# A change to a kernel

A Trainium2 kernel in Tile for eight cores. Each change is traced through the code before it is run; then its result is given, and at the end why.

## The inputs

From the reference program:

~~~python
kernel_name = 'mk_seq_postln_d1_jaxref_r4_19c1e3'
~~~

The reference program's inputs, by name, type and shape, before any split over the cores:

~~~text
L0_attn_x: bfloat16 [4, 1024, 512]
L0_attn_w_qkv: bfloat16 [512, 6144]
L0_attn_w_o: bfloat16 [2048, 512]
L0_ffn_router_w: bfloat16 [32, 512]
L0_ffn_e_bias: bfloat16 [32]
L0_ffn_W_gate: bfloat16 [32, 512, 256]
L0_ffn_W_up: bfloat16 [32, 512, 256]
L0_ffn_W_down: bfloat16 [32, 256, 512]
L0_ffn_shared_gate: bfloat16 [512, 512]
L0_ffn_shared_up: bfloat16 [512, 512]
L0_ffn_shared_down: bfloat16 [512, 512]
~~~

## The kernel

This version passes the check below. Parts that the changes do not touch are left out, as marked.

~~~python
import numpy as np
import ml_dtypes
import concourse.bass as bass
import concourse.tile as tile
from concourse import mybir
_N_CORES = 8
F32 = mybir.dt.float32
BF = mybir.dt.bfloat16
I32 = mybir.dt.int32
U32 = mybir.dt.uint32
ALU = mybir.AluOpType
ACT = mybir.ActivationFunctionType
AX = mybir.AxisListType
GROUPS = [list(range(8))]
ALL8 = ("core_a", "core_b", "hbm")
B, S, D = 4, 1024, 512
NH, DH = 16, 128
E, K, I = 32, 4, 256
CAP = 160
# ... lines 20 to 30 left out
def _consts():
# ... lines 32 to 36 left out
    pb, pj, pr = t // 32, (t % 32) // 8, t % 8
    blk = pb * 8 + pr
# ... lines 39 to 70 left out
class _Sched:
    def __init__(self, caps):
# ... lines 73 to 82 stand in the diff
    def run(self, gens):
        n = len(gens)
        live, end, req = list(range(n)), [self.now] * n, [None] * n
        def step(i):
            self.now = end[i]
# ... lines 88 to 94 left out
        while live:
            best = None
            moved = False
            for i in list(live):
# ... lines 99 to 106 left out
                names, dur, gap = r
# ... lines 108 to 110 left out
                if best is None or key < best[0] - 0.05:
                    best = (key, i, e, dur, st)
# ... lines 113 to 115 left out
            key, i, e, dur, st = best
            t = max(t, key)
            end[i] = self.eng[e] = st + dur
            self.picked = e
            step(i)
def _seq(*parts):
    for p in parts:
        if callable(p):
            p = p()
        if p is not None:
            yield from p
def _until(cond):
    while not cond():
        yield cond
def kernel(tc: tile.TileContext, ins: dict, outs: list) -> None:
# ... lines 131 to 140 left out
    x1_dram = nc.dram_tensor("x1_all", [B * S, D], BF)
    y_dram = [nc.dram_tensor(f"y_all{i}", [E * CAP, D], BF) for i in range(3)]
    from contextlib import ExitStack
    with ExitStack() as st:
# ... lines 145 to 150 left out
        psO = st.enter_context(tc.tile_pool(name="psO", bufs=1, space=bass.MemoryType.PSUM))
        psM = st.enter_context(tc.tile_pool(name="psM", bufs=2, space=bass.MemoryType.PSUM))
        def pipeline(slow):
# ... lines 154 to 158 left out
            xn0 = big.tile([128, 8, D], BF, name="xn", tag="xn", bufs=2)
# ... lines 160 to 166 left out
            xown = keep.tile([128, B, D], BF, name="xown")
# ... lines 168 to 173 left out
            wo_sb = wp.tile([128, 16, D], BF, name="wo_sb")
# ... lines 175 to 177 left out
            rwn = big.tile([32, D], BF, name="rwn", tag="pr", bufs=8)
# ... lines 179 to 199 left out
            def load_router():
                yield from sc.get("pm")
                yield "P", 0.3, 0.0
                ps = psM.tile([128, 4, 32], BF, name="pm")
                for c in range(4):
                    nc.tensor.transpose(ps[:, c, :], rwn[:, c * 128:(c + 1) * 128], ident[:32, :32])
                yield "V", 0.2, 0.2
                nc.vector.tensor_copy(rwT[:], ps[:])
                sc.put("pm")
            def load_T(w, name, dst):
# ... lines 210 to 213 left out
                for dk in range(4):
                    yield from sc.get("pm")
                    yield "P", 0.45, 6.0 if dk == 0 else 0.0
                    p = psM.tile([128, 512], BF, name="pm")
# ... lines 218 to 223 left out
                dst.append(t)
            wd_sb = wp.tile([128, 4, 2, 512], BF, name="wd_sb")
            def load_experts():
                yield from sc.get("wvx")
                wgu = big.tile([128, 2, 4, 4, 256], BF, name="wgu", tag="wvx", bufs=1)
                wg_sb, wu_sb = wgu[:, 0], wgu[:, 1]
                for j in range(4):
                    nc.sync.dma_start(out=wg_sb[:, j], in_=wg[j].rearrange("(c p) i -> p c i", p=128))
                    nc.sync.dma_start(out=wu_sb[:, j], in_=wu[j].rearrange("(c p) i -> p c i", p=128))
                    nc.sync.dma_start(out=wd_sb[:, j], in_=wd[j].rearrange("(c p) d -> p c d", p=128))
                wexp.extend((wg_sb, wu_sb))
            carry = [keep.tile([32, 1], F32, name=f"carry{b}") for b in range(B + 1)]
# ... lines 236 to 242 left out
            def transpose_x0():
                xT = xTs[0]
                for n in range(8):
                    yield from sc.get("pm")
                    yield "P", 0.45, 0.0
                    p = psM.tile([128, 512], BF, name="pm")
# ... lines 249 to 253 left out
            xoT = keep.tile([128, B, 4, 128], BF, name="xoT")
            def transpose_own():
                for b in range(B):
                    yield from sc.get("pm")
                    yield "P", 0.45, 0.0
                    p = psM.tile([128, 512], BF, name="pm")
# ... lines 260 to 264 left out
            def gather_xT(b):
                yield from sc.get("xT")
                yield "G", 0.1, 0.3
                xT = big.tile([128, 8, 4, 128], BF, name="xT", bufs=2)
                xTs.append(xT)
                with tc.collective(replica_groups=GROUPS, stream="x", shared_outs=[xT[:]], sems=1) as cc:
                    (s,) = cc.sems
                    inc = cc.remote_dma_broadcast_einops(xT[:], xoT[:, b], remote_sem=s, repeat="R p c f -> S p R c f")
                    cc.wait_inc(s, inc, acquire=[xT[:]])
            vT = big.tile([128, B, 2, 8, 128], F32, name="vT", bufs=1)
            def project_v():
                for c16 in range(16):
                    r, h = c16 // 2, c16 % 2
                    yield from sc.get("pm")
                    for c in range(4):
                        if c % 2 == 0:
                            yield "P", 0.53, 0.0
                        if c == 0:
                            p = psM.tile([128, 512], F32, name="pm")
                        nc.tensor.matmul(p[:].rearrange("p (b t) -> p b t", b=B), wv_sb[:, c, c16 * 128:(c16 + 1) * 128],
                                         xoT[:, :, c, :], start=(c == 0), stop=(c == 3))
                    yield "VA", 0.6, 0.2
                    ev()(vT[:, :, h, r, :], p[:].rearrange("p (b t) -> p b t", b=B))
                    sc.put("pm")
                sc.put("wvx")
                done.add("v")
            qks = {}
            def project(b):
                xT = xTs[b]
                qks[b] = {}
                for h in range(2):
                    for s2 in (1, 0):
                        yield from sc.get("qk")
                        t = qks[b][h, s2] = big.tile([128, S], BF, name="qk", bufs=8)
                        for half in range(2):
                            yield from sc.get("pm")
                            for c in range(4):
                                if c % 2 == 0:
                                    yield "P", 0.53, (2.9 if b and h == 0 and s2 and not half and c == 0 else 0.0)
                                if c == 0:
                                    p = psM.tile([128, 512], F32, name="pm")
                                nc.tensor.matmul(p[:].rearrange("p (r t) -> p r t", r=4),
                                                 wq_sb[:, c, s2, h * 128:(h + 1) * 128],
                                                 xT[:, half * 4:(half + 1) * 4, c, :], start=(c == 0), stop=(c == 3))
                            yield "VA", 0.6, 0.2
                            ev()(t[:, half * 512:(half + 1) * 512], p[:])
                            sc.put("pm")
                    done.add(("qk", b, h))
                sc.put("xT")
            def scores(b, h, qt):
                p = psS.tile([128, S], F32, name="S")
                for half in range(2):
                    nc.tensor.matmul(p[:, half * 512:(half + 1) * 512], qks[b][h, 0][:, qt * 128:(qt + 1) * 128],
# ... lines 318 to 323 stand in the diff
                rs = sm.tile([128, 2, 8], F32, name="rsum")
                rb = sm.tile([128, 2, 8], BF, name="rb")
# ... lines 326 to 338 stand in the diff
                    with nc.allow_low_precision(reason="the reciprocal row sums are matmul operands"):
                        nc.vector.reciprocal(rb[:, h, qt:qt + 1], rs[:, h, qt:qt + 1])
                steps = [(h, qt) for h in range(2) for qt in range(8)]
                LAG = 3
                for i, (h, qt) in enumerate(steps):
                    if qt == 0:
                        yield from _until(lambda: ("qk", b, h) in done)
                        yield from sc.get("cps") if h == 0 else ()
                    yield "P", 0.75, 0.7
# ... lines 348 to 351 left out
                    if slow:
                        m = sm.tile([128, 1], F32, name="slow_m")
                        nc.vector.reduce_max(m[:], p[:], axis=AX.X)
# ... lines 355 to 359 left out
                    sc.eng["A"] = max(sc.eng["A"], sc.now) + 1.1
# ... lines 361 to 364 left out
                for i in range(LAG):
                    yield "P", 0.25, 0.9
# ... lines 367 to 370 left out
                sc.put("cps")
            def count_safe(b):
# ... lines 373 to 386 left out
                accs.append(acc)
            def exchange_c(b):
                yield from _until(lambda: b in rsums)
                c4 = c4s[b]
                yield from sc.get("pm")
                yield "P", 0.4, 0.8
                p = psM.tile([4, 8, 128], BF, name="pm")
# ... lines 394 to 396 left out
                cs = sm.tile([4, 8, 128], BF, name="csend", bufs=1)
                nc.vector.tensor_copy(cs[:, 0:4], p[:, 0:4])
                nc.scalar.copy(cs[:, 4:8], p[:, 4:8])
                sc.put("pm")
                yield "G", 0.05, 0.3
                crecv = sm.tile([4, 8, 128], BF, name="crecv")
                with tc.collective(replica_groups=GROUPS, stream="c", shared_outs=[crecv[:]], sems=1) as cc:
                    (s,) = cc.sems
# ... lines 405 to 418 stand in the diff
                    (s,) = cc.sems
                    inc = cc.remote_dma_broadcast_einops(frecv[:], fs[:], remote_sem=s, rearrange="R p S f -> S p R f")
                    cc.wait_inc(s, inc, acquire=[frecv[:]])
                flags.append(frecv)
            def layernorm_stats(t):
# ... lines 424 to 442 left out
                yield "V", 0.2, 0.0
                rs = sm.tile([128, 1], F32, name="bnrs", bufs=4)
# ... lines 445 to 451 stand in the diff
                yield from sc.get("pa")
                pa = psO.tile([128, 512], F32, name="pa")
                for i in range(5):
# ... lines 455 to 461 stand in the diff
                        nc.vector.tensor_tensor(vc[h][:, half * 4:(half + 1) * 4, :], p[:], vT[:, b, h, half * 4:(half + 1) * 4, :], op=ALU.mult)
                        sc.put("pm")
                    if i >= 1:
                        yield "P", 1.1, 0.2 if i == 4 else 0.0
                        h, half = (i - 1) // 2, (i - 1) % 2
                        for r in range(half * 4, half * 4 + 4):
# ... lines 468 to 473 stand in the diff
                sc.put("pa")
# ... lines 475 to 478 left out
                x1h = sm.tile([128, D], BF, name="x1h")
                nc.scalar.activation(x1h[:], t[:], ACT.Identity, bias=nmr[:], scale=rs[:])
# ... lines 481 to 486 stand in the diff
                yield from sc.get("pm")
                yield "P", 0.8, 0.2
                p = psM.tile([128, 8, 128], BF, name="pm")
# ... lines 490 to 495 left out
                nc.vector.tensor_copy(x1T[:], p[:, 0:4, :])
# ... lines 497 to 511 stand in the diff
                nc.vector.reciprocal(sc0[:], ex[:])
# ... lines 513 to 520 left out
                nc.vector.reduce_max(gs[:], pr6[:], axis=AX.X)
# ... lines 522 to 530 left out
                nc.vector.reduce_sum(gm[:], g3[:], axis=AX.X)
# ... lines 532 to 538 left out
                nc.vector.max_index(mi[:], m8[:], mk[:])
# ... lines 540 to 558 stand in the diff
                tk["ei"] = ei
# ... lines 560 to 562 left out
                nc.vector.reduce_sum(w4[:], ow[:], axis=AX.X)
                yield "V", 0.7, 0.0
                wsum = sm.tile([128, 1], F32, name="r_ws")
                nc.vector.reduce_sum(wsum[:], w4[:], axis=AX.X)
# ... lines 567 to 569 left out
                wk = keep.tile([128, 4], F32, name=f"wk{b}")
# ... lines 571 to 585 stand in the diff
                tk = tks[b]
                sgT, suT, sdT = shT
# ... lines 588 to 590 left out
                for ik in range(4):
                    yield from sc.get("pm")
                    yield "P", 0.55, 0.0
                    pg = psM.tile([128, 2, 128], F32, name="pm")
                    for c in range(4):
                        nc.tensor.matmul(pg[:, 0, :], sgT[:, c, ik * 128:(ik + 1) * 128], x1T[:, c, :], start=(c == 0), stop=(c == 3))
                    for c in range(4):
                        nc.tensor.matmul(pg[:, 1, :], suT[:, c, ik * 128:(ik + 1) * 128], x1T[:, c, :], start=(c == 0), stop=(c == 3))
                    yield "A", 0.3, 0.2
                    th = sm.tile([128, 128], F32, name="sh_th", bufs=1)
                    nc.scalar.activation(th[:], pg[:, 0, :], ACT.Tanh, scale=0.5)
                    yield "V", 0.45, 0.2
                    tg = sm.tile([128, 128], F32, name="sh_tg", bufs=1)
                    nc.vector.scalar_tensor_tensor(tg[:], th[:], 1.0, pg[:, 0, :], op0=ALU.add, op1=ALU.mult)
                    nc.vector.scalar_tensor_tensor(h[:, ik, :], tg[:], 0.5, pg[:, 1, :], op0=ALU.mult, op1=ALU.mult)
                    sc.put("pm")
                yield from sc.get("pm")
                yield "P", 1.1, 0.2
                pd = psM.tile([128, 512], F32, name="pm")
# ... lines 610 to 615 left out
                done.add(("sh", b))
# ... lines 617 to 629 left out
            def rows(b):
                yield from _until(lambda: b in placed and (b == 0 or "row" in tks[b - 1]))
                tk, call = tks[b], calls[b]
# ... lines 633 to 635 left out
                pf = sm.tile([32, 1], F32, name="p_pf")
                tot = sm.tile([32, 1], F32, name="p_tot")
                nc.vector.tensor_tensor(tmp[:], cnt, ltm[:], op=ALU.mult)
                nc.vector.reduce_sum(pf[:], tmp[:], axis=AX.X)
                nc.vector.tensor_tensor(pf[:], pf[:], carry[b][:], op=ALU.add)
                nc.vector.reduce_sum(tot[:], cnt, axis=AX.X)
                yield "V", 0.5, 0.0
                nc.vector.tensor_tensor(carry[b + 1][:], tot[:], carry[b][:], op=ALU.add)
                nc.vector.tensor_scalar(pf[:], pf[:], 200.0, None, op0=ALU.min)
                dg = sm.tile([32, 32], BF, name="p_dg")
                nc.vector.tensor_scalar(dg[:], ident[:32, :32], pf[:], None, op0=ALU.mult)
                compact = b >= 2 and not slow
                if compact:
                    yield "V", 0.3, 0.0
                    st = sm.tile([32, 1], F32, name="p_st", bufs=1)
# ... lines 651 to 681 stand in the diff
                if compact:
                    nc.tensor.matmul(pp[:, 32:64], ones32[:], dg2[:], start=True, stop=True)
                yield "V", 0.45, 0.2
                pm = sm.tile([128, 4, 32], F32, name="p_pm", bufs=1)
                nc.vector.tensor_tensor(pm[:], tk["oh"][:], pp[:, 0:32].unsqueeze(1).broadcast_to([128, 4, 32]), op=ALU.mult)
                p4 = sm.tile([128, 4], F32, name="p_p4")
                nc.vector.reduce_sum(p4[:], pm[:], axis=AX.X)
# ... lines 689 to 692 left out
                if compact:
                    ob = sm.tile([128, 32], F32, name="p_ob", bufs=1)
                    nc.vector.tensor_tensor(ob[:], pp[:, 32:64], cbase[:], op=ALU.add)
                    nc.vector.tensor_tensor(pm[:], tk["oh"][:], ob[:].unsqueeze(1).broadcast_to([128, 4, 32]), op=ALU.mult)
                    nc.vector.reduce_sum(rowf[:], pm[:], axis=AX.X)
# ... lines 698 to 704 stand in the diff
                nc.vector.tensor_copy(row[:], rowf[:])
                nc.vector.tensor_scalar(row[:], row[:], 0, E * CAP - 1, op0=ALU.max, op1=ALU.min)
                tk["wv"], tk["row"] = wv, row
            def experts(batches, ydst):
                yield from _until(lambda: batches[-1] in placed and len(wexp) == 2)
                wg_sb, wu_sb = wexp
# ... lines 711 to 724 stand in the diff
                nc.vector.tensor_scalar(dp[lo:hi, 0:128], dtab[lo:hi, :], ex[lo:hi], 200.0, op0=ALU.add, op1=ALU.min)
# ... lines 726 to 731 left out
                nc.vector.scalar_tensor_tensor(ohs[lo:hi], stab[lo:hi], en[lo:hi], ge[lo:hi], op0=ALU.is_lt, op1=ALU.mult)
# ... lines 733 to 759 stand in the diff
                    yield "VA", 0.45, 0.2
                    ev()(xgT[:, :, i * 128:(i + 1) * 128], pt[:].rearrange("p (c t) -> p c t", c=4))
                    sc.put("pm")
                for j in range(4):
                    yield from sc.get("S")
                    yield from sc.get("pr", 1)
                    yield "P", 0.7, 0.2 if j == 0 else 0.0
                    sl = slice(j * CAP, (j + 1) * CAP)
                    p = psS.tile([128, 2, 512], F32, name="S")
                    pG = p[:, 0, 0:2 * CAP].rearrange("p (i s) -> p i s", i=2)
                    pU = p[:, 1, 0:2 * CAP].rearrange("p (i s) -> p i s", i=2)
                    for u, (w, pp) in enumerate(((wg_sb, pG), (wu_sb, pU))):
                        for it in range(2):
                            for c in range(4):
                                nc.tensor.matmul(pp[:, it, :], w[:, j, c, it * 128:(it + 1) * 128], xgT[:, c, sl], start=(c == 0), stop=(c == 3))
                        if u == 0:
                            yield "P", 0.7, 0.0
                    sc.eng["A"] = max(sc.eng["A"], sc.now) + 0.4
# ... lines 778 to 786 left out
                    ysb = big.tile([80, 2, D], BF, name="ysb", tag="qk", bufs=8)
                    for c in range(2):
                        yield from sc.get("pm")
                        yield "P", 0.55, 0.2
                        py = psM.tile([80, D], F32, name="pm")
                        for it in range(2):
                            nc.tensor.matmul(py[:], hh[:, it, c * 80:(c + 1) * 80], wd_sb[:, j, it, :], start=(it == 0), stop=(it == 1))
                        yield "VA", 0.55, 0.2
                        sc.put("pm")
                        ev()(ysb[:, c, :], py[:])
# ... lines 797 to 816 stand in the diff
                nc.vector.tensor_tensor(en[lo:hi], pe[lo:hi], dtab[lo:hi, 127:128], op=ALU.add)
                ex = sm.tile([128, 1], F32, name="e_ex")
# ... lines 819 to 828 stand in the diff
                nc.vector.tensor_copy(cs[lo:hi], pc[lo:hi])
                ce = sm.tile([128, 1], F32, name="e_ce", bufs=1)
                nc.vector.tensor_tensor(ce[lo:hi], pc[lo:hi], ln[lo:hi], op=ALU.add)
                ge = sm.tile([128, 128], BF, name="e_ge1", bufs=1)
# ... lines 833 to 846 stand in the diff
                ct = sm.tile([128, 1], F32, name="e_ct")
                nc.vector.tensor_scalar(le[:], pg[:, 0:128], pidx[:], None, op0=ALU.is_le, op1=ALU.add, accum_out=ct[:])
# ... lines 849 to 858 stand in the diff
                yield from sc.get("pm")
                yield "P", 0.3, 0.0
                pk = psM.tile([128, 4, 128], F32, name="pm")
# ... lines 862 to 868 left out
                yield "P", 0.45, max(0.0, gt - sc.now)
                pt = psM.tile([128, 512], BF, name="pm")
                for c in range(4):
                    nc.tensor.transpose(pt[:, c * 128:(c + 1) * 128], xg[:, c * 128:(c + 1) * 128], ident[:])
                yield "V", 0.4, 0.2
# ... lines 874 to 882 stand in the diff
                        nc.tensor.matmul(py[:], hs[j][:, it, :], wd_sb[:, j, it, :], start=(j == 0 and it == 0), stop=(j == 3 and it == 1))
                for j in range(4):
                    yield from sc.get("S")
                    yield "P", 1.1, 0.2 if j == 0 else 0.0
                    p = psS.tile([128, 2, 4, 128], F32, name="S")
# ... lines 888 to 894 left out
                    sc.eng["A"] = max(sc.eng["A"], sc.now) + 0.4
                    if j > 0:
                        yield "P", 0.53, 0.0
# ... lines 898 to 904 left out
                    hs.append(hh)
                    sc.put("S")
                yield "P", 0.53, 0.2
                down(3)
                sc.put("pr", 3)
# ... lines 910 to 930 stand in the diff
                    yg = big.tile([128, D], BF, name="yg", tag="qk", bufs=8)
                    nc.gpsimd.indirect_dma_start(out=yg[:], out_offset=None, in_=ysrc[:, :],
                                                 in_offset=bass.IndirectOffsetOnAxis(ap=tk["row"][:, k:k + 1], axis=0))
                    ygs.append(yg)
                    nc.scalar.activation(dw[:, k], ident[:], ACT.Copy, scale=tk["wv"][:, k:k + 1])
                yield from _until(lambda: ("sh", b) in done)
                yield from sc.get("pm")
                yield "P", 1.1, max(0.0, gt - sc.now)
                pa = psM.tile([128, D], F32, name="pm")
                for k in range(4):
                    nc.tensor.matmul(pa[:], dw[:, k], ygs[k][:], start=(k == 0), stop=(k == 3))
                sc.put("qk", 4)
                sc.put("pr", 1)
                yield from sc.get("pr", 2)
                yield "V", 0.65, 0.2
                t2 = big.tile([128, D], F32, name="tsum2", tag="pr", bufs=8)
                nc.vector.tensor_tensor(t2[:], pa[:], tk["x1s"][:], op=ALU.add)
                sc.put("pm")
                mv, rs = yield from layernorm_stats(t2[:])
                yield "V", 0.4, 0.0
                y = big.tile([128, D], BF, name="yfin", tag="pr", bufs=8)
                nc.vector.tensor_scalar(y[:], t2[:], mv[:, 0:1], rs[:], op0=ALU.subtract, op1=ALU.mult)
                sc.put("pr", 2)
                yield from sc.get("xT")
                yield "G", 0.05, 0.2
                every = big.tile([128, 8, D], BF, name="every", tag="xT", bufs=2)
                with tc.collective(replica_groups=GROUPS, stream="o", shared_outs=[every[:]], sems=1) as cc:
                    (s,) = cc.sems
# ... lines 959 to 966 stand in the diff
            eng = {mybir.EngineType.PE, mybir.EngineType.Activation, mybir.EngineType.DVE, mybir.EngineType.Pool}
            def new_slots(b, ydst):
                return experts([b], ydst) if slow else experts_last(b, ydst)
            def free(tag):
                sc.put(tag)
            def attend_all():
                for b in range(B):
                    yield from attend(b)
                sc.caps["pr"] = 8
            def chain(b):
                return _seq(exchange_c(b), tokens(b))
            def full_experts():
                return _seq(load_T(sg, "sgT", shT), load_T(su, "suT", shT), load_T(sd, "sdT", shT), experts([0, 1], y_dram[0]))
            def safe():
                for b in range(B):
                    yield from _until(lambda: b in rsums)
                    yield from count_safe(b)
                yield from _until(lambda: 3 in placed)
                yield from exchange_flags()
            with tc.manual_schedule(engines=eng):
# ... lines 987 to 996 stand in the diff
                fl = sm.tile([1, 1], F32, name="fl")
                nc.vector.reduce_sum(fl[:], frecv[0:1, :, 0], axis=AX.X)
                for b in range(2, B):
                    if "over" in tks[b]:
                        nc.vector.tensor_tensor(fl[:], fl[:], tks[b]["over"][:], op=ALU.add)
                flag = sm.tile([1, 1], I32, name="flag")
                nc.vector.tensor_copy(flag[:], fl[:])
            return flag
        flag = pipeline(False)
# ... lines 1006 to 1008 left out
~~~

## The check

Each version is built for the chip and then run in the instruction-level simulator with its race detector on. The run must end, and the outputs must be finite and agree with the reference within bounds. A version can fail by a data race, a semaphore race, a deadlock, NaN or inf, wrong values, a read of memory that it has not written, or a refusal by the build. The simulator fills memory that was never written with NaN and refuses most reads of bytes that still belong to an earlier tile. Tile gives a tile its slot at its first write; tiles of one tag take their slots in the order in which the code first writes them, while other ready work may be reordered; a deadlock over slots is found when the kernel is built.

## Change 1, to the kernel above

~~~diff
--- before.py
+++ after.py
@@ -73,10 +73,21 @@
         self.caps, self.used = dict(caps), {k: 0 for k in caps}
         self.eng = dict(P=0.0, V=0.0, A=0.0, G=0.0)
         self.now = 0.0
+        self.dma = 0.0
+        self.slots = [0, 1]
+    def xfer(self, dur):
+        self.dma = max(self.dma, self.now + 0.6) + dur
+        return self.dma + 0.7
     def get(self, tag, n=1):
         while self.used[tag] + n > self.caps[tag]:
             yield lambda: self.used[tag] + n <= self.caps[tag]
         self.used[tag] += n
+    def get_slot(self):
+        while not self.slots:
+            yield lambda: bool(self.slots)
+        return self.slots.pop()
+    def put_slot(self, slot):
+        self.slots.append(slot)
     def put(self, tag, n=1):
         self.used[tag] -= n
         assert self.used[tag] >= 0, tag
@@ -318,6 +329,10 @@
                                      qks[b][h, 1][:, half * 512:(half + 1) * 512], start=True, stop=True)
                 return p
             accs = []
+            bank = psO.tile([128, 512], F32, name="bank")
+            def small_ps(slot, p, n):
+                o = 128 + 144 * slot
+                return bank[:p, o:o + n]
             c4s, rsums = {}, {}
             def attend(b):
                 c4 = c4s[b] = big.tile([128, 8, 4], BF, name="c4", bufs=2)
@@ -326,13 +341,13 @@
                 prs, cps = {}, {}
                 def colsum(h, qt):
                     if qt == 0:
-                        cps[h] = psO.tile([128, 8, 8], F32, name="cps")
+                        cps[h] = bank[:, 64 * h:64 * h + 64].rearrange("p (q k) -> p q k", q=8)
                     for kt in range(8):
                         nc.tensor.matmul(cps[h][:, qt, kt:kt + 1], prs[h, qt][:, kt * 128:(kt + 1) * 128],
                                          rb[:, h, qt:qt + 1], start=True, stop=True)
                     if qt == 7:
                         cs = sm.tile([128, 8], F32, name="cs")
-                        nc.vector.reduce_sum(cs[:], cps[h][:].rearrange("p q k -> p k q"), axis=AX.X)
+                        nc.vector.reduce_sum(cs[:], cps[h].rearrange("p q k -> p k q"), axis=AX.X)
                         nc.vector.tensor_copy(c4[:, :, h], cs[:])
                         nc.vector.tensor_tensor(c4[:, :, 2 + h], cs[:], c4[:, :, h], op=ALU.subtract)
                 def recip(h, qt):
@@ -405,14 +420,15 @@
                     inc = cc.remote_dma_broadcast_einops(crecv[:], cs[:], remote_sem=s, rearrange="R p S f -> S p R f")
                     cc.wait_inc(s, inc, acquire=[crecv[:]])
                 crs[b] = crecv
+                ct[b] = sc.xfer(0.2) + 0.6
             def exchange_flags():
-                yield from sc.get("pm")
+                slot = yield from sc.get_slot()
                 yield "P", 0.1, 0.5
-                pf = psM.tile([4, 1], F32, name="pm")
+                pf = small_ps(slot, 4, 1)
                 nc.tensor.matmul(pf[:], accs[3][:], ones1[:], start=True, stop=True)
                 fs = sm.tile([4, 8, 8], BF, name="fsend", bufs=1)
                 nc.vector.tensor_scalar(fs[:], pf[:].unsqueeze(2).broadcast_to([4, 8, 8]), 2048.0 * B - 0.5, None, op0=ALU.is_lt)
-                sc.put("pm")
+                sc.put_slot(slot)
                 yield "G", 0.1, 0.5
                 frecv = sm.tile([4, 8, 8], BF, name="frecv", bufs=1)
                 with tc.collective(replica_groups=GROUPS, stream="c", shared_outs=[frecv[:]], sems=1) as cc:
@@ -445,7 +461,7 @@
                 nc.vector.tensor_scalar(rs[:], y[:], RS_C, None, op0=ALU.mult)
                 return mv, rs
             def tokens(b):
-                yield from _until(lambda: b in crs and "v" in done and (b == 0 or b - 1 in tks) and (b < 2 or "row" in tks[b - 2]))
+                yield from _until(lambda: b in crs and "v" in done)
                 crecv = crs[b]
                 yield from sc.get("pr", 2)
                 vc = [big.tile([128, 8, 128], BF, name="vc", tag="pr", bufs=8) for _ in range(2)]
@@ -455,7 +471,7 @@
                     if i < 4:
                         h, half = i // 2, i % 2
                         yield from sc.get("pm")
-                        yield "P", 0.27, 2.3 if i == 0 else 0.0
+                        yield "P", 0.27, max(0.0, ct[b] - sc.now) if i == 0 else 0.0
                         p = psM.tile([128, 4, 128], F32, name="pm")
                         nc.tensor.matmul(p[:], hsel[:, h, :], crecv[:, half * 4:(half + 1) * 4, :], start=True, stop=True)
                         yield "V", 0.65, 0.2
@@ -468,6 +484,7 @@
                             nc.tensor.matmul(pa[:], vc[h][:, r, :], wo_sb[:, 2 * r + h, :],
                                              start=(i == 1 and r == 0), stop=(i == 4 and r == 7))
                 sc.put("pr", 2)
+                yield from _until(lambda: (b == 0 or b - 1 in placed) and (b < 2 or "row" in tks[b - 2]))
                 yield "V", 0.65, 0.3
                 t = sm.tile([128, D], F32, name="tsum", bufs=1)
                 nc.vector.tensor_tensor(t[:], pa[:], xown[:, b, :], op=ALU.add)
@@ -481,6 +498,7 @@
                 x1 = keep.tile([128, D], F32, name=f"x1s{b}")
                 nc.vector.tensor_scalar(x1[:], t[:], mv[:, 0:1], rs[:], op0=ALU.subtract, op1=ALU.mult)
                 exchange_x1(b, dict(x1h=x1h))
+                x1t[b] = sc.xfer(2.9)
                 yield "V", 0.55, 0.35
                 x1l = sm.tile([128, D], BF, name="x1l", bufs=1)
                 nc.vector.tensor_tensor(x1l[:], x1[:], x1h[:], op=ALU.subtract)
@@ -497,15 +515,15 @@
                 x1lT = sm.tile([128, 4, 128], BF, name="x1lT", bufs=1)
                 nc.scalar.copy(x1lT[:], p[:, 4:8, :])
                 sc.put("pm")
-                yield from sc.get("pm")
+                slot = yield from sc.get_slot()
                 yield "P", 0.3, 0.3
-                pl = psM.tile([128, 32], F32, name="pm")
+                pl = small_ps(slot, 128, 32)
                 for c in range(8):
                     nc.tensor.matmul(pl[:], (x1T if c < 4 else x1lT)[:, c % 4, :], rwT[:, c % 4, :], start=(c == 0), stop=(c == 7))
                 yield "A", 0.25, 0.2
                 ex = sm.tile([128, 32], F32, name="r_ex")
                 nc.scalar.activation(ex[:], pl[:], ACT.Exp, scale=-1.0)
-                sc.put("pm")
+                sc.put_slot(slot)
                 yield "V", 1.6, 0.25
                 nc.vector.tensor_scalar(ex[:], ex[:], 1.0, None, op0=ALU.add)
                 sc0 = sm.tile([128, 32], F32, name="r_sc0")
@@ -540,19 +558,19 @@
                 oh = keep.tile([128, 4, 32], BF, name=f"oh{b}")
                 nc.vector.tensor_tensor(oh[:], iota32[:].unsqueeze(1).broadcast_to([128, 4, 32]),
                                         mi[:, 0:4].unsqueeze(2).broadcast_to([128, 4, 32]), op=ALU.is_equal)
-                yield from sc.get("pm")
+                slot = yield from sc.get_slot()
                 yield "P", 0.25, 0.2
-                pc = psM.tile([32, 128], F32, name="pm")
+                pc = small_ps(slot, 32, 128)
                 for k in range(4):
                     nc.tensor.matmul(pc[:], oh[:, k, :], upper[:], start=(k == 0), stop=(k == 3))
                 yield "V", 0.2, 0.2
                 cT = sm.tile([32, 128], BF, name="cT")
                 nc.vector.tensor_copy(cT[:], pc[:])
-                sc.put("pm")
+                sc.put_slot(slot)
                 yield "G", 0.05, 0.2
                 tk = tks[b] = dict(x1h=x1h, cT=cT, oh=oh, x1s=x1, x1T=x1T)
                 calls[b] = exchange_tok(b, tk)
-                sent = sc.now
+                sent = sc.xfer(0.3)
                 yield "V", 0.65, 0.0
                 ei = keep.tile([128, 4], F32, name=f"ei{b}")
                 nc.vector.tensor_copy(ei[:], mi[:, 0:4])
@@ -571,15 +589,15 @@
                 nc.vector.tensor_scalar(wk[:], w4[:], wr[:], 2.5, op0=ALU.mult, op1=ALU.mult)
                 tk["wk"] = wk
                 call = calls[b]
-                yield from sc.get("pm")
-                yield "P", 0.4, max(0.0, sent + 2.6 - sc.now)
-                p = psM.tile([128, 128], F32, name="pm")
+                slot = yield from sc.get_slot()
+                yield "P", 0.4, max(0.0, sent + 0.6 - sc.now)
+                p = small_ps(slot, 128, 128)
                 for r in range(8):
                     nc.tensor.matmul(p[32 * b:32 * b + 32, :], sel[:, r, :], call[:, r, :], start=(r == 0), stop=(r == 7),
                                      tile_position=(0, 32 * b))
                 yield "V", 0.2, 0.2
                 nc.vector.tensor_copy(dtab[32 * b:32 * b + 32, :], p[32 * b:32 * b + 32, :])
-                sc.put("pm")
+                sc.put_slot(slot)
                 placed.add(b)
             def shared(b):
                 yield from _until(lambda: b in placed and len(shT) == 3)
@@ -651,31 +669,31 @@
                     nc.vector.tensor_scalar(st[:], carry[b][:], float(CAP), None, op0=ALU.min)
                     new = sm.tile([32, 1], BF, name="p_new", bufs=1)
                     nc.vector.scalar_tensor_tensor(new[:], carry[b + 1][:], float(CAP), st[:], op0=ALU.min, op1=ALU.subtract)
-                    yield from sc.get("pm")
+                    slot = yield from sc.get_slot()
                     yield "P", 0.1, 0.2
-                    pb = psM.tile([32, 1], F32, name="pm")
+                    pb = small_ps(slot, 32, 1)
                     nc.tensor.matmul(pb[:], slte[:], new[:], start=True, stop=True)
                     yield "V", 0.6, 0.2
                     off = sm.tile([32, 1], F32, name="p_off", bufs=1)
                     nc.vector.tensor_tensor(off[:], pb[:], st[:], op=ALU.subtract)
                     ov = sm.tile([32, 1], F32, name="p_ov", bufs=1)
                     nc.vector.tensor_tensor(ov[:], pb[:], new[:], op=ALU.add)
-                    sc.put("pm")
+                    sc.put_slot(slot)
                     ovb = sm.tile([32, 1], BF, name="p_ovb", bufs=1)
                     nc.vector.tensor_scalar(ovb[:], ov[:], 128.5, None, op0=ALU.is_gt)
                     dg2 = sm.tile([32, 32], BF, name="p_dg2", bufs=1)
                     nc.vector.tensor_scalar(dg2[:], ident[:32, :32], off[:], None, op0=ALU.mult)
-                    yield from sc.get("pm")
+                    slot = yield from sc.get_slot()
                     yield "P", 0.1, 0.2
-                    po = psM.tile([1, 1], F32, name="pm")
+                    po = small_ps(slot, 1, 1)
                     nc.tensor.matmul(po[:], ovb[:], ones32[:, 0:1], start=True, stop=True)
                     yield "V", 0.15, 0.2
                     tk["over"] = sm.tile([1, 1], F32, name="p_over")
                     nc.vector.tensor_copy(tk["over"][:], po[:])
-                    sc.put("pm")
-                yield from sc.get("pm")
+                    sc.put_slot(slot)
+                slot = yield from sc.get_slot()
                 yield "P", 0.35, 0.2
-                pp = psM.tile([128, 64], F32, name="pm")
+                pp = small_ps(slot, 128, 64)
                 for k in range(4):
                     nc.tensor.matmul(pp[:, 0:32], upper[:], tk["oh"][:, k, :], start=(k == 0), stop=False)
                 nc.tensor.matmul(pp[:, 0:32], ones32[:], dg[:], start=False, stop=True)
@@ -698,7 +716,7 @@
                     nc.vector.tensor_tensor(rowf[:], rowf[:], p4[:], op=ALU.add)
                 else:
                     nc.vector.scalar_tensor_tensor(rowf[:], tk["ei"][:], float(CAP), p4[:], op0=ALU.mult, op1=ALU.add)
-                sc.put("pm")
+                sc.put_slot(slot)
                 yield "V", 0.5, 0.0
                 nc.vector.tensor_scalar(rowf[:], rowf[:], -1.0, float(E * CAP - 1), op0=ALU.add, op1=ALU.min)
                 row = keep.tile([128, 4], I32, name=f"row{b}")
@@ -711,14 +729,14 @@
                 lo, hi = 32 * batches[0], 32 * (batches[-1] + 1)
                 yield from sc.get("xn", 2)
                 yield from sc.get("pr", 1)
-                yield from sc.get("pm")
+                slot = yield from sc.get_slot()
                 yield "P", 0.1, 0.2
-                pe = psM.tile([128, 1], F32, name="pm")
+                pe = small_ps(slot, 128, 1)
                 nc.tensor.matmul(pe[:hi, :], tri[:hi, :hi], dtab[:hi, 127:128], start=True, stop=True)
                 yield "V", 0.8, 0.2
                 ex = sm.tile([128, 1], F32, name="e_ex")
                 nc.vector.tensor_copy(ex[lo:hi], pe[lo:hi])
-                sc.put("pm")
+                sc.put_slot(slot)
                 en = sm.tile([128, 1], F32, name="e_en")
                 nc.vector.tensor_tensor(en[lo:hi], ex[lo:hi], dtab[lo:hi, 127:128], op=ALU.add)
                 dp = sm.tile([128, 129], BF, name="e_dp")
@@ -733,27 +751,28 @@
                 idx = sm.tile([128, 5], I32, name="e_idx")
                 xg = big.tile([128, 5, D], BF, name="xg", tag="xn", bufs=2)
                 for i in range(5):
-                    yield from sc.get("pm")
+                    slot = yield from sc.get_slot()
                     yield "P", 0.15, 0.2 if i == 0 else 0.0
-                    pg = psM.tile([128, 132], F32, name="pm")
+                    pg = small_ps(slot, 128, 132)
                     nc.tensor.matmul(pg[:, 0:129], ohs[lo:hi, i * 128:(i + 1) * 128], dp[lo:hi, :], start=True, stop=True)
                     yield "V", 0.45, 0.2
                     le = sm.tile([128, 128], F32, name="e_le", bufs=1)
                     ct = sm.tile([128, 1], F32, name="e_ct")
                     nc.vector.tensor_scalar(le[:], pg[:, 0:128], sval[:, i:i + 1], None, op0=ALU.is_le, op1=ALU.add, accum_out=ct[:])
                     nc.vector.tensor_tensor(idx[:, i:i + 1], ct[:], pg[:, 128:129], op=ALU.add)
-                    sc.put("pm")
+                    sc.put_slot(slot)
                 yield "V", 0.1, 0.0
                 sc.put("pr", 1)
                 nc.vector.tensor_scalar(idx[:], idx[:], 0, B * S - 1, op0=ALU.max, op1=ALU.min)
-                yield "G", 0.7, 0.2
+                yield "G", 0.7, max(0.2, x1t[batches[-1]] - sc.now)
+                gt = [sc.xfer(0.8) + 1.2 for i in range(5)]
                 for i in range(5):
                     nc.gpsimd.indirect_dma_start(out=xg[:, i, :], out_offset=None, in_=x1_dram[:, :],
                                                  in_offset=bass.IndirectOffsetOnAxis(ap=idx[:, i:i + 1], axis=0))
                 xgT = big.tile([128, 4, 640], BF, name="xgT", tag="xn", bufs=2)
                 for i in range(5):
                     yield from sc.get("pm")
-                    yield "P", 0.45, 2.5 if i == 0 else 0.0
+                    yield "P", 0.45, max(0.0, gt[i] - sc.now)
                     pt = psM.tile([128, 512], BF, name="pm")
                     for c in range(4):
                         nc.tensor.transpose(pt[:, c * 128:(c + 1) * 128], xg[:, i, c * 128:(c + 1) * 128], ident[:])
@@ -797,20 +816,21 @@
                     sc.put("pr", 1)
                     yield "G", 0.05, 0.3
                     sc.put("qk")
+                    arr = sc.xfer(3.6)
                     yv = ydst[:, :].rearrange("(r j c p) d -> j p r c d", r=8, j=4, p=80)[j]
                     with tc.collective(replica_groups=GROUPS, stream="y", shared_outs=[yv], sems=1) as cc:
                         (s,) = cc.sems
                         inc = cc.remote_dma_broadcast_einops(yv, ysb[:], remote_sem=s, repeat="R p c f -> S p R c f")
                         cc.wait_inc(s, inc, acquire=[yv])
                 sc.put("xn", 2)
-                ready[id(ydst)] = sc.now + 5.0
+                ready[id(ydst)] = arr
             def experts_last(b, ydst):
                 yield from _until(lambda: b in placed and len(wexp) == 2)
                 wg_sb, wu_sb = wexp
                 lo, hi = 32 * b, 32 * b + 32
-                yield from sc.get("pm")
+                slot = yield from sc.get_slot()
                 yield "P", 0.1, 0.2
-                pe = psM.tile([128, 1], F32, name="pm")
+                pe = small_ps(slot, 128, 1)
                 nc.tensor.matmul(pe[:hi, :], tri[:hi, :hi], dtab[:hi, 127:128], start=True, stop=True)
                 yield "V", 0.5, 0.2
                 en = sm.tile([128, 1], F32, name="e_en")
@@ -819,10 +839,10 @@
                 nc.vector.tensor_scalar(ex[lo:hi], pe[lo:hi], float(CAP), None, op0=ALU.min)
                 ln = sm.tile([128, 1], BF, name="e_ln", bufs=1)
                 nc.vector.scalar_tensor_tensor(ln[lo:hi], en[lo:hi], float(CAP), ex[lo:hi], op0=ALU.min, op1=ALU.subtract)
-                sc.put("pm")
-                yield from sc.get("pm")
+                sc.put_slot(slot)
+                slot = yield from sc.get_slot()
                 yield "P", 0.1, 0.2
-                pc = psM.tile([128, 1], F32, name="pm")
+                pc = small_ps(slot, 128, 1)
                 nc.tensor.matmul(pc[:], slt[lo:hi, :], ln[lo:hi, :], start=True, stop=True)
                 yield "V", 0.9, 0.2
                 cs = sm.tile([128, 1], F32, name="e_cs", bufs=1)
@@ -833,14 +853,14 @@
                 nc.vector.tensor_scalar(ge[lo:hi], iota128[lo:hi], cs[lo:hi], None, op0=ALU.is_ge)
                 oh = sm.tile([128, 128], BF, name="e_oh1", bufs=1)
                 nc.vector.scalar_tensor_tensor(oh[lo:hi], iota128[lo:hi], ce[lo:hi], ge[lo:hi], op0=ALU.is_lt, op1=ALU.mult)
-                sc.put("pm")
+                sc.put_slot(slot)
                 yield "V", 0.3, 0.0
                 dp = sm.tile([128, 129], BF, name="e_dp")
                 nc.vector.tensor_scalar(dp[lo:hi, 0:128], dtab[lo:hi, :], cs[lo:hi], 255.0, op0=ALU.add, op1=ALU.min)
                 nc.vector.tensor_copy(dp[lo:hi, 128:129], basec[lo:hi])
-                yield from sc.get("pm")
+                slot = yield from sc.get_slot()
                 yield "P", 0.15, 0.2
-                pg = psM.tile([128, 132], F32, name="pm")
+                pg = small_ps(slot, 128, 132)
                 nc.tensor.matmul(pg[:, 0:129], oh[lo:hi, :], dp[lo:hi, :], start=True, stop=True)
                 yield "V", 0.6, 0.2
                 le = sm.tile([128, 128], F32, name="e_le", bufs=1)
@@ -849,10 +869,10 @@
                 idx = sm.tile([128, 1], I32, name="e_idx1", bufs=1)
                 nc.vector.tensor_tensor(idx[:], ct[:], pg[:, 128:129], op=ALU.add)
                 nc.vector.tensor_scalar(idx[:], idx[:], 0, B * S - 1, op0=ALU.max, op1=ALU.min)
-                sc.put("pm")
+                sc.put_slot(slot)
                 yield from sc.get("pr", 3)
-                yield "G", 0.15, 0.2
-                gt = sc.now + 2.2
+                yield "G", 0.15, max(0.2, x1t[b] - sc.now)
+                gt = sc.xfer(0.4) + 1.2
                 xg = big.tile([128, D], BF, name="xg1", tag="pr", bufs=8)
                 nc.gpsimd.indirect_dma_start(out=xg[:], out_offset=None, in_=x1_dram[:, :],
                                              in_offset=bass.IndirectOffsetOnAxis(ap=idx[:, 0:1], axis=0))
@@ -874,9 +894,8 @@
                 sc.put("pm")
                 xgT = big.tile([128, 4, 128], BF, name="xgT1", tag="pr", bufs=8)
                 nc.vector.tensor_copy(xgT[:], pt[:].rearrange("p (c t) -> p c t", c=4))
-                tag = "cps" if b == B - 1 else "pa"
-                yield from sc.get(tag)
-                py = psO.tile([128, D], F32, name=tag)
+                yield from sc.get("pa")
+                py = psO.tile([128, D], F32, name="pa")
                 hs = []
                 def down(j):
                     for it in range(2):
@@ -910,21 +929,21 @@
                 yield "V", 0.65, 0.2
                 ysb = sm.tile([128, D], BF, name="ysb1", bufs=1)
                 nc.vector.tensor_copy(ysb[:], py[:])
-                sc.put(tag)
+                sc.put("pa")
                 yield "G", 0.05, 0.2
                 yv = ydst[0:1024, :].rearrange("(r p) d -> p r d", r=8)
                 with tc.collective(replica_groups=GROUPS, stream="y", shared_outs=[yv], sems=1) as cc:
                     (s,) = cc.sems
                     inc = cc.remote_dma_broadcast_einops(yv, ysb[:], remote_sem=s, repeat="R p f -> S p R f")
                     cc.wait_inc(s, inc, acquire=[yv])
-                ready[id(ydst)] = sc.now + 4.0
+                ready[id(ydst)] = sc.xfer(2.9)
             def finish(b, ysrc):
                 yield from _until(lambda: id(ysrc) in ready and b in tks and "row" in tks[b] and ("qk", 3, 1) in done)
                 tk = tks[b]
                 yield from sc.get("qk", 4)
                 yield from sc.get("pr", 1)
                 yield "G", 0.5, max(0.0, ready[id(ysrc)] - sc.now)
-                gt = sc.now + 2.5
+                gt = sc.xfer(1.8) + 1.2
                 ygs = []
                 dw = big.tile([128, 4, 128], BF, name="dw", tag="pr", bufs=8)
                 for k in range(4):
@@ -959,8 +978,10 @@
                     inc = cc.remote_dma_broadcast_einops(every[:], y[:], remote_sem=s, repeat="R p f -> S p R f")
                     cc.wait_inc(s, inc, acquire=[every[:]])
                 nc.sync.dma_start(out=out[b].rearrange("(r p) d -> p r d", p=128), in_=every[:])
+                sc.xfer(2.9)
+                sc.xfer(3.2)
                 sc.put("xT")
-            tks, crs, calls, shT, wexp, flags = {}, {}, {}, [], [], []
+            tks, crs, calls, shT, wexp, flags, ct, x1t = {}, {}, {}, [], [], [], {}, {}
             placed, ready, done = set(), {}, set()
             sc = _Sched(dict(pm=2, S=1, pr=4, qk=8, xn=2, xT=2, pa=1, cps=1, wvx=1))
             sc.used.update(xn=1, xT=1, wvx=1)
@@ -987,10 +1008,11 @@
                 sc.run([_seq(transpose_x0(), lambda: free("xn"), project(0), transpose_own(), gather_xT(1))])
                 ys = [y_dram[0], y_dram[0], y_dram[1], y_dram[2]]
                 sc.run([
-                    attend_all(), chain(0), chain(1), chain(2), chain(3), new_slots(3, y_dram[2]), rows(3), finish(3, ys[3]),
-                    _seq(lambda: project(1), project_v(), load_router(), gather_xT(2), load_experts(), lambda: project(2),
+                    chain(0), chain(1), chain(2), chain(3), new_slots(3, y_dram[2]), rows(0), rows(1), full_experts(), attend_all(),
+                    rows(3), finish(3, ys[3]),
+                    _seq(load_router(), project_v(), lambda: project(1), gather_xT(2), load_experts(), lambda: project(2),
                          gather_xT(3), lambda: project(3)),
-                    full_experts(), new_slots(2, y_dram[1]), rows(0), rows(1), rows(2),
+                    new_slots(2, y_dram[1]), rows(2),
                     _seq(*[shared(b) for b in range(B)]), finish(0, ys[0]), finish(1, ys[1]), finish(2, ys[2]), safe(),
                 ])
                 frecv = flags[0]
~~~

### Trace

1. Hunks in order.
   - `_Sched` gains `dma`, `slots=[0,1]`, `xfer`, `get_slot` and `put_slot`. All are Python bookkeeping for issue order.
   - `bank` is a `[128,512]` F32 tile in `psO`, with `small_ps` views at columns 128 and 272.
   - `cps[h]` becomes columns 64h..64h+63 of `bank`.
   - `pf`, `pl`, `pc`, the dtab `p`, `pb`, `po`, `pp`, `pe` and `pg` move from tag `pm` to bank slots.
   - `ct`, `x1t`, `sent`, `gt`, `arr` and `ready` are timing numbers.
   - The wait in `tokens` is split, with the second half after the `pa` matmuls.
   - `experts_last` always uses `pa`.
   - The generator list is reordered.

2. Space. `bank` is 512 × 4 = 2048 bytes, exactly one bank. The `psO` tags were `cps` (one bank) and `pa` (one bank). They are now `bank` and `pa`, and `py` under name `cps` is gone. The bank count does not change.

3. Column ranges. `cps[0]` is 0..63 and `cps[1]` is 64..127. `o = 128 + 144 * slot` gives 128..271 and 272..415. The widest request is 132: 128..259 and 272..403. Nothing overlaps, the last column is below 512, and every offset is a multiple of four bytes.

4. New names. `ct` and `x1t` are created in the line with `tks, crs, calls`, before `sc.run`. `experts` and `experts_last` assign `ct = sm.tile(...)`, which is local to them. Neither reads the dictionary `ct`. `exchange_c` and `tokens` only subscript it on the printed lines. `ct[b]` is set directly after `crs[b]` with no yield between, so `tokens(b)`, released by `b in crs`, finds it. `x1t[b]` is written before `placed.add(b)`, and both expert functions wait on `placed`. `arr` is set in each of the four trips of `j` before its use.

5. Are slots always returned? Each `get_slot` on the printed lines has one `put_slot` on the same path. `rows(2)` with `compact` takes and returns one for `pb`, one for `po`, then one for `pp`; `rows(0)` takes only the `pp` one. `experts` cycles one slot five times. No printed holder asks for another slot or tag before returning its own, so slots cannot form a cycle.

6. Do accumulation groups mix in the shared bank? The Trainium skill's PSUM page says `first_mm` clears the bits of the whole bank in the written quadrants, so a second group opening inside an unfinished one would break it. `pl` issues c = 0..7 after one yield with none inside. `pc` issues four, dtab eight, and `pp` four plus the `ones32` product. Then `pp[:, 32:64]` starts after the first group stopped. `colsum` columns are each start and stop. The PE engine is in the manual schedule, so traced order holds there and each group is contiguous. Clearing leaves finished data untouched.

7. Reads of bytes never written. `pg` is read at 0:128 and 128:129; the matmul writes 0:129. `pe[lo:hi]` lies inside `[:hi]`. For b = 3 the dtab product writes partitions 96..127 and reads only those. `cps[h]` has all 64 columns written by qt, kt = 0..7 before the sum at qt 7. These close.

8. Does VectorE or ScalarE now meet PE on one bank? A slot 0 reader such as `nc.vector.tensor_copy(cT[:], pc[:])` can be traced near a slot 1 matmul, or near `colsum`. All are views of the single tile `bank`. Tile orders any same-bank pair of two engines inside one tensor, so PE and readers take turns. WAR of `cps[0]` for batch b+1 against the sum of batch b is covered the same way.

9. The exception is two PE writes from different row tiles. `nc.tensor.matmul(pc[:], slt[lo:hi, :], ln[lo:hi, :], ...)` in `experts_last(2)` contracts partitions 64..95, and for b = 3 it contracts 96..127. `pb` in `rows(2)` contracts 32 rows of `slte` against the 32 partitions of `new`, evidently row tile 0. Both write `bank`, in quadrant 0. Both generators start once 2 is placed, so the two may be adjacent in PE order with no reader between. The PSUM page says different row tiles may not write one bank at once. Before, they had separate `psM` tiles. This does not close by any printed wait. To collide they must run simultaneously. Each is a one-column matmul behind its own VectorE producer (`ln` and `new`), and those producers run serially on one engine. `pc` would have to be delayed until `pb` is ready. The later `pg` has 129 columns with the same row tile, but its `dp` also comes from VectorE. A real but narrow exposure remains.

10. Moved wait in `tokens`. `pa` is now held while waiting for `b - 1 in placed`. Does `tokens(b-1)` need `pa` again? It releases `pa` after the tsum add, and its later printed lines use `pm` and slots only. `tokens(2)` also waits for `"row" in tks[0]`, and `rows(0)` needs slots alone. `tks[b-2]` is not evaluated until `b-1` is placed, so it has no KeyError. Could `tokens(1)` take `pa` before `tokens(0)`? `crs` fills in attend order, and chain(0) is stepped first, so no order seen does that.

11. `pr` count. `tokens(2)` and `tokens(3)` may hold 2 + 2 of `pr` while waiting for `pa`. The holder, `tokens(1)`, has already run `sc.put("pr", 2)` and waits on `tokens(0)`, which shows no further `pr` request. Progress continues.

12. `experts_last(2)` may hold `pr` 3 and wait for `pa` held by `tokens(3)`. The latter needs 2 placed (true) and `rows(1)`, which asks for neither tag. With b = 3 now also on `pa`, every token holder has finished by the time 3 is placed. `py` is released after its copy.

13. Reordered list. `load_router` now comes first and frees `rwn` earlier. `project_v` precedes `project(1)`, and both inputs exist after the first run. `load_experts` still follows `sc.put("wvx")`. `crecv` tiles are consumed earlier, not later. `tokens(b)` past its second wait now needs `placed`, stricter than `tks`, so its `bufs=1` tiles are less entangled. The bodies of `load_T` and `attend` are partly left out.

14. Weighing. Names, columns, groups, slots and tags all close. The riskiest new access is the row-tile pair of step 9, which is possible but not certain and is kept apart by VectorE producers. The other shared-bank accesses are closed by the single tile `bank`. The forecast is a pass, with a bank conflict as the main alternative.

Verdict before the run: it passes the check (chance of passing: 64 in 100).

### Result

The version failed with a data race.

~~~text
concourse.bass_interp.WorkerRaceCondition: Worker process crashed during simulation: 1 (exit code 1), 2 (exit code 1), 4 (exit code 1), 5 (exit code 1), 8 (exit code 1)
Worker 1 raised bass_rust.PsumBankConflict: PSUM bank conflict (core 0): PE WRITE(bank_193) and the earlier PE WRITE(bank_193) both use PSUM bank 4, partitions 0-31, and nothing orders them: the earlier instruction is PE instruction #2526 and engine PE is only synchronized with PE instructions through #2512. PSUM collision: two Tensor Engine matmuls from different row tiles (stationary operands at SBUF partitions 64 and 0, tiling mode 32x128) write the same PSUM bank quadrant (partitions 0-127 and 0-127) without ordering. The PE array runs different row tiles of one tiling mode concurrently; o [cut]
Prior Instruction I-2558 :  PE Matmult out=[dt.float32@bank_193_set+128:[[512, 128], [1, 129]]] in=[dt.bfloat16@e_dp_2542_set+8256:[[129, 32], [1, 129]], dt.bfloat16@e_oh1_2536_set+8192:[[128, 32], [1, 128]]] start_tensor_calc=True stop_tensor_calc=True tile_size=(32, 128) tile_position=(64, 0) ldweights=False  update:S[PE_88]++1 layer=timed_kernel
Current Instruction I-2566 :  PE Matmult out=[dt.float32@bank_193_set+272:[[512, 128], [1, 32]]] in=[dt.bfloat16@p_dg_2443_set:[[32, 32], [1, 32]], dt.bfloat16@c_ones32_158_set:[[128, 32], [1, 128]]] start_tensor_calc=False stop_tensor_calc=True tile_size=(32, 128) tile_position=(0, 0) ldweights=False  layer=timed_kernel
Prior Instruction Traceback:
File "kernel.py", line 1027, in kernel
flag = pipeline(False)
File "kernel.py", line 1010, in pipeline
sc.run([
File "kernel.py", line 131, in run
step(i)
File "kernel.py", line 100, in step
req[i] = next(gens[i])
~~~

## Trying a fix

Step 9 found this fault. I-2558 is `pg` of `experts_last(2)`, `tile_position=(64, 0)`, slot 0; I-2566 is the `ones32`/`dg` product of `pp`, `(0, 0)`, slot 1. Products starting at `lo` need their own `psM` tiles: `pc`, both `pg`; `experts([b])` repeats the slip when `slow`.

~~~diff
--- before.py
+++ after.py
@@ -752,7 +752,7 @@
                 xg = big.tile([128, 5, D], BF, name="xg", tag="xn", bufs=2)
                 for i in range(5):
-                    slot = yield from sc.get_slot()
+                    yield from sc.get("pm")
                     yield "P", 0.15, 0.2 if i == 0 else 0.0
-                    pg = small_ps(slot, 128, 132)
+                    pg = psM.tile([128, 132], F32, name="pm")
                     nc.tensor.matmul(pg[:, 0:129], ohs[lo:hi, i * 128:(i + 1) * 128], dp[lo:hi, :], start=True, stop=True)
                     yield "V", 0.45, 0.2
@@ -761,5 +761,5 @@
                     nc.vector.tensor_scalar(le[:], pg[:, 0:128], sval[:, i:i + 1], None, op0=ALU.is_le, op1=ALU.add, accum_out=ct[:])
                     nc.vector.tensor_tensor(idx[:, i:i + 1], ct[:], pg[:, 128:129], op=ALU.add)
-                    sc.put_slot(slot)
+                    sc.put("pm")
                 yield "V", 0.1, 0.0
                 sc.put("pr", 1)
@@ -841,7 +841,7 @@
                 nc.vector.scalar_tensor_tensor(ln[lo:hi], en[lo:hi], float(CAP), ex[lo:hi], op0=ALU.min, op1=ALU.subtract)
                 sc.put_slot(slot)
-                slot = yield from sc.get_slot()
+                yield from sc.get("pm")
                 yield "P", 0.1, 0.2
-                pc = small_ps(slot, 128, 1)
+                pc = psM.tile([128, 1], F32, name="pm")
                 nc.tensor.matmul(pc[:], slt[lo:hi, :], ln[lo:hi, :], start=True, stop=True)
                 yield "V", 0.9, 0.2
@@ -854,12 +854,12 @@
                 oh = sm.tile([128, 128], BF, name="e_oh1", bufs=1)
                 nc.vector.scalar_tensor_tensor(oh[lo:hi], iota128[lo:hi], ce[lo:hi], ge[lo:hi], op0=ALU.is_lt, op1=ALU.mult)
-                sc.put_slot(slot)
+                sc.put("pm")
                 yield "V", 0.3, 0.0
                 dp = sm.tile([128, 129], BF, name="e_dp")
                 nc.vector.tensor_scalar(dp[lo:hi, 0:128], dtab[lo:hi, :], cs[lo:hi], 255.0, op0=ALU.add, op1=ALU.min)
                 nc.vector.tensor_copy(dp[lo:hi, 128:129], basec[lo:hi])
-                slot = yield from sc.get_slot()
+                yield from sc.get("pm")
                 yield "P", 0.15, 0.2
-                pg = small_ps(slot, 128, 132)
+                pg = psM.tile([128, 132], F32, name="pm")
                 nc.tensor.matmul(pg[:, 0:129], oh[lo:hi, :], dp[lo:hi, :], start=True, stop=True)
                 yield "V", 0.6, 0.2
@@ -870,5 +870,5 @@
                 nc.vector.tensor_tensor(idx[:], ct[:], pg[:, 128:129], op=ALU.add)
                 nc.vector.tensor_scalar(idx[:], idx[:], 0, B * S - 1, op0=ALU.max, op1=ALU.min)
-                sc.put_slot(slot)
+                sc.put("pm")
                 yield from sc.get("pr", 3)
                 yield "G", 0.15, max(0.2, x1t[b] - sc.now)
~~~

After the patch, the printed products left in `bank` start at partition 0, as far as the printed slices show, so no two distinct row tiles share it. The moved products take separate `psM` tiles, and each `pm` is returned before another tag is requested. PSUM space stays the same. The issue order shifts, and left-out lines could hide a slot-order deadlock or another conflict that this one masked; a pass is more likely. Chance of passing: 80 in 100.

The patched version passed the check.

The run confirms that moving `pc` and both `pg` to `psM` removes the reported conflict; the patched version was not run on a chip. The patch cures the fault and gives up three of the change's moves into `bank`, so those outputs compete for the two `pm` tiles again. The hunks in `experts` matter to this fault only where `slow` gives a nonzero `lo`; no run tested them alone. No other printed place needs mending.

## Why change 1 failed

The skill's PSUM page decides it: different row tiles must not write one bank at the same time, and software has to order them. Before the change, live outputs had separate `psM` tiles, and reuse followed the readers.

A chip could meet this fault: the page measured error 1004 at four or more columns. This pair was not run there, and four `upper` products stand between the two in traced order, so their overlap is not shown.

The trace in hindsight. Step 9 found the mechanism and then discounted it. It paired `pc` with `pb` and set `pg` aside with "its `dp` also comes from VectorE". Serial VectorE producers do not keep two PE writes apart: `dg` is produced before `rows` takes a slot, so it can already be ready when `pg` issues. No wait links `pg` to `pp`, and the two slots let both be live together.

"To collide they must run simultaneously" used the wrong test for the check, which asks for ordering; the two writes need not be neighbours in the queue. Step 9 also said that both generators start once 2 is placed, but `rows(2)` waits for `"row" in tks[1]` as well and `experts_last` for `len(wexp) == 2`. Neither wait orders the two PE writes.

Listing the operands in `experts_last` and `rows` would have shown 32-row matmuls at 64 or 96 against several at 0 (`dg`, `dg2`, `new`, `ovb`). Of these only `dg` and `dg2` meet a stationary operand 128 columns wide, as `pc` and `pg` have, so step 9's `pb` was not the closest match to the reported 32x128 mode.

Step 14 then ranked an unclosed fault below a pass. Step 8's single-tile argument holds only between two engines. No second fault showed in the patched version, which moves `pc` and both `pg`.

To carry over. When separate PSUM tiles are merged into views of one bank, list the row tile and tiling mode of each matmul that writes it. Two different row tiles of one mode that write the same bank and quadrant need a wait or an explicit drain that orders them, or PSUM tiles of their own, since disjoint columns and PE queue order do not protect them.
